# Moving the expert-dispatch split from four images to five, with the spare-row fill and dispatch pacing reworked on the GpSimd queue

A Trainium2 kernel in raw Bass, reviewed for correctness before it was run.

## The reference

~~~python
import numpy as np
import jax
import jax.numpy as jnp
def _softmax(x, axis=-1):
    return jax.nn.softmax(x, axis=axis)
def _gelu(x):
    return jax.nn.gelu(x, approximate=True)
def _silu(x):
    return jax.nn.silu(x)
def _sigmoid(x):
    return jax.nn.sigmoid(x)
def _layernorm(x, axis=-1, eps=1e-05):
    m = jnp.mean(x, axis=axis, keepdims=True)
    v = jnp.var(x, axis=axis, keepdims=True)
    return (x - m) / jnp.sqrt(v + eps)
def _scatter_add(tgt, idx, src, axis=0):
    return tgt.at[idx].add(src)
def _segment_sum(src, seg, n):
    return jax.ops.segment_sum(src, seg, n)
kernel_name = 'mk_conv_attn_hybrid_d2_conv_nhwc256_r2_6d79b2'
def setup_inputs(seed: int=0):
    np.random.seed(seed)
    _w = jnp.asarray
    def _rec_inputs():
        import jax
        import jax.numpy as jnp
        _gk = jax.random.key(seed)
        x = 7.22e-05 + 1 * jax.random.normal(jax.random.fold_in(_gk, 1), (8, 32, 32, 128), jnp.float32)
        return x
    x = _rec_inputs()
    def _L0_conv_setup():
        import jax, jax.numpy as jnp
        import numpy as np
        K = 3
        FILTERS = 128
        GC = 16
        G = FILTERS // GC
        key = jax.random.key(seed)
        ks = jax.random.split(key, 5)
        B, H, W, C = (8, 32, 32, FILTERS)
        red = FILTERS // 4
        x = jax.random.normal(ks[0], (B, H, W, C), dtype=jnp.float32)
        W1 = jax.random.normal(ks[1], (C, red), dtype=jnp.float32) * 0.05
        b1 = jnp.zeros((red,), dtype=jnp.float32)
        W2 = jax.random.normal(ks[2], (red, K * K * G), dtype=jnp.float32) * 0.05
        b2 = jnp.zeros((K * K * G,), dtype=jnp.float32)
        return {'x': x, 'W1': W1, 'b1': b1, 'W2': W2, 'b2': b2}
    _L0_conv_all = _L0_conv_setup()
    _L0_conv_in = {k: v for k, v in _L0_conv_all.items() if k in ('W1', 'b1', 'W2', 'b2')}
    del _L0_conv_all
    def _L1_attn_setup():
        import jax, jax.numpy as jnp
        import numpy as np
        B, N, DIM = (8, 4096, 128)
        HEADS, LOCAL_HEADS, WINDOW = (8, 1, 32)
        HD = DIM // HEADS
        MLP_HIDDEN = 512
        EPS = 1e-05
        def layer_norm(x, g, b):
            mu = jnp.mean(x, axis=-1, keepdims=True)
            var = jnp.var(x, axis=-1, keepdims=True)
            return (x - mu) * jax.lax.rsqrt(var + EPS) * g + b
        def look_around(t, pad_value=0.0):
            nw = t.shape[1]
            pads = [(0, 0), (1, 1)] + [(0, 0)] * (t.ndim - 2)
            p = jnp.pad(t, pads, constant_values=pad_value)
            return jnp.concatenate([p[:, i:i + nw] for i in range(3)], axis=2)
        def local_attn(q, k, v):
            b, n, d = q.shape
            nw = n // WINDOW
            scale = d ** (-0.5)
            bq = q.reshape(b, nw, WINDOW, d) * scale
            bk = look_around(k.reshape(b, nw, WINDOW, d))
            bv = look_around(v.reshape(b, nw, WINDOW, d))
            ticker = jnp.arange(n).reshape(1, nw, WINDOW)
            bq_k = look_around(ticker, pad_value=-1)
            pad_mask = (bq_k == -1)[:, :, None, :]
            dots = jnp.einsum('bnie,bnje->bnij', bq, bk)
            dots = jnp.where(pad_mask, -1000000000.0, dots)
            attn = jax.nn.softmax(dots, axis=-1)
            out = jnp.einsum('bnij,bnje->bnie', attn, bv)
            return out.reshape(b, n, d)
        def linear_attn(q, k, v):
            d = q.shape[-1]
            qs = jax.nn.softmax(q, axis=-1) * d ** (-0.5)
            ks = jax.nn.softmax(k, axis=-2)
            ctx = jnp.einsum('bhnd,bhne->bhde', ks, v)
            return jnp.einsum('bhnd,bhde->bhne', qs, ctx)
        key = jax.random.key(seed)
        ks = jax.random.split(key, 8)
        s = 0.02
        return {'x': jax.random.normal(ks[0], (B, N, DIM), jnp.float32), 'norm1_g': jnp.ones((DIM,), jnp.float32), 'norm1_b': jnp.zeros((DIM,), jnp.float32), 'Wq': jax.random.normal(ks[1], (DIM, DIM), jnp.float32) * s, 'Wkv': jax.random.normal(ks[2], (DIM, DIM), jnp.float32) * s, 'Wproj': jax.random.normal(ks[3], (DIM, DIM), jnp.float32) * s, 'bproj': jnp.zeros((DIM,), jnp.float32), 'norm2_g': jnp.ones((DIM,), jnp.float32), 'norm2_b': jnp.zeros((DIM,), jnp.float32), 'W1': jax.random.normal(ks[4], (MLP_HIDDEN, DIM), jnp.float32) * s, 'b1': jnp.zeros((MLP_HIDDEN,), jnp.float32), 'W2': jax.random.normal(ks[5], (DIM, MLP_HIDDEN), jnp.float32) * s, 'b2': jnp.zeros((DIM,), jnp.float32)}
    _L1_attn_all = _L1_attn_setup()
    _L1_attn_in = {k: v for k, v in _L1_attn_all.items() if k in ('norm1_g', 'norm1_b', 'Wq', 'Wkv', 'Wproj', 'bproj', 'norm2_g', 'norm2_b', 'W1', 'b1', 'W2', 'b2')}
    del _L1_attn_all
    def _L1_ffn_setup():
        import jax, jax.numpy as jnp
        import numpy as np
        N_EXPERTS = 8
        TOP_K = 2
        key = jax.random.key(seed)
        ks = jax.random.split(key, 5)
        B, T, C, E, H = (8, 1024, 128, 8, 341)
        scale = 1.0 / np.sqrt(C)
        return {'x': jax.random.normal(ks[0], (B, T, C), dtype=jnp.float32), 'router_w': jax.random.normal(ks[1], (E, C), dtype=jnp.float32) * scale, 'w1': jax.random.normal(ks[2], (E, H, C), dtype=jnp.float32) * scale, 'w2': jax.random.normal(ks[3], (E, C, H), dtype=jnp.float32) * (1.0 / np.sqrt(H)), 'w3': jax.random.normal(ks[4], (E, H, C), dtype=jnp.float32) * scale}
    _L1_ffn_all = _L1_ffn_setup()
    _L1_ffn_in = {k: v for k, v in _L1_ffn_all.items() if k in ('router_w', 'w1', 'w2', 'w3')}
    del _L1_ffn_all
    return {'x': x, 'L0_conv_W1': _L0_conv_in['W1'], 'L0_conv_b1': _L0_conv_in['b1'], 'L0_conv_W2': _L0_conv_in['W2'], 'L0_conv_b2': _L0_conv_in['b2'], 'L1_attn_norm1_g': _L1_attn_in['norm1_g'], 'L1_attn_norm1_b': _L1_attn_in['norm1_b'], 'L1_attn_Wq': _L1_attn_in['Wq'], 'L1_attn_Wkv': _L1_attn_in['Wkv'], 'L1_attn_Wproj': _L1_attn_in['Wproj'], 'L1_attn_bproj': _L1_attn_in['bproj'], 'L1_attn_norm2_g': _L1_attn_in['norm2_g'], 'L1_attn_norm2_b': _L1_attn_in['norm2_b'], 'L1_attn_W1': _L1_attn_in['W1'], 'L1_attn_b1': _L1_attn_in['b1'], 'L1_attn_W2': _L1_attn_in['W2'], 'L1_attn_b2': _L1_attn_in['b2'], 'L1_ffn_router_w': _L1_ffn_in['router_w'], 'L1_ffn_w1': _L1_ffn_in['w1'], 'L1_ffn_w2': _L1_ffn_in['w2'], 'L1_ffn_w3': _L1_ffn_in['w3']}
def reference(x, L0_conv_W1, L0_conv_b1, L0_conv_W2, L0_conv_b2, L1_attn_norm1_g, L1_attn_norm1_b, L1_attn_Wq, L1_attn_Wkv, L1_attn_Wproj, L1_attn_bproj, L1_attn_norm2_g, L1_attn_norm2_b, L1_attn_W1, L1_attn_b1, L1_attn_W2, L1_attn_b2, L1_ffn_router_w, L1_ffn_w1, L1_ffn_w2, L1_ffn_w3):
    import jax
    import jax.numpy as jnp
    def _L0_conv_ref(x, W1, b1, W2, b2):
        import jax, jax.numpy as jnp
        import numpy as np
        K = 3
        FILTERS = 128
        GC = 16
        G = FILTERS // GC
        b, h, w, c = x.shape
        kk = K * K
        wgt = jnp.einsum('bhwc,cd->bhwd', x, W1) + b1
        wgt = jnp.einsum('bhwd,de->bhwe', wgt, W2) + b2
        wgt = wgt.transpose(0, 3, 1, 2).reshape(b, G, 1, kk, h, w)
        pad = (K - 1) // 2
        xp = jnp.pad(x, ((0, 0), (pad, K - 1 - pad), (pad, K - 1 - pad), (0, 0)))
        patches = jnp.stack([xp[:, i:i + h, j:j + w, :] for i in range(K) for j in range(K)], axis=3)
        out = patches.reshape(b, h, w, kk * c).transpose(0, 3, 1, 2).reshape(b, G, GC, kk, h, w)
        out = jnp.einsum('bgokhw,bgckhw->bgchw', wgt, out)
        out = out.reshape(b, FILTERS, h, w).transpose(0, 2, 3, 1)
        return out
    def _L1_attn_ref(x, norm1_g, norm1_b, Wq, Wkv, Wproj, bproj, norm2_g, norm2_b, W1, b1, W2, b2):
        import jax, jax.numpy as jnp
        import numpy as np
        B, N, DIM = (8, 4096, 128)
        HEADS, LOCAL_HEADS, WINDOW = (8, 1, 32)
        HD = DIM // HEADS
        MLP_HIDDEN = 512
        EPS = 1e-05
        def layer_norm(x, g, b):
            mu = jnp.mean(x, axis=-1, keepdims=True)
            var = jnp.var(x, axis=-1, keepdims=True)
            return (x - mu) * jax.lax.rsqrt(var + EPS) * g + b
        def look_around(t, pad_value=0.0):
            nw = t.shape[1]
            pads = [(0, 0), (1, 1)] + [(0, 0)] * (t.ndim - 2)
            p = jnp.pad(t, pads, constant_values=pad_value)
            return jnp.concatenate([p[:, i:i + nw] for i in range(3)], axis=2)
        def local_attn(q, k, v):
            b, n, d = q.shape
            nw = n // WINDOW
            scale = d ** (-0.5)
            bq = q.reshape(b, nw, WINDOW, d) * scale
            bk = look_around(k.reshape(b, nw, WINDOW, d))
            bv = look_around(v.reshape(b, nw, WINDOW, d))
            ticker = jnp.arange(n).reshape(1, nw, WINDOW)
            bq_k = look_around(ticker, pad_value=-1)
            pad_mask = (bq_k == -1)[:, :, None, :]
            dots = jnp.einsum('bnie,bnje->bnij', bq, bk)
            dots = jnp.where(pad_mask, -1000000000.0, dots)
            attn = jax.nn.softmax(dots, axis=-1)
            out = jnp.einsum('bnij,bnje->bnie', attn, bv)
            return out.reshape(b, n, d)
        def linear_attn(q, k, v):
            d = q.shape[-1]
            qs = jax.nn.softmax(q, axis=-1) * d ** (-0.5)
            ks = jax.nn.softmax(k, axis=-2)
            ctx = jnp.einsum('bhnd,bhne->bhde', ks, v)
            return jnp.einsum('bhnd,bhde->bhne', qs, ctx)
        b, n, c = x.shape
        h = layer_norm(x, norm1_g, norm1_b)
        q = h @ Wq.T
        kv = h @ Wkv.T
        split_heads = lambda t: t.reshape(b, n, HEADS, HD).transpose(0, 2, 1, 3)
        q, k, v = (split_heads(q), split_heads(kv), split_heads(kv))
        lq, gq = (q[:, :LOCAL_HEADS], q[:, LOCAL_HEADS:])
        lk, gk = (k[:, :LOCAL_HEADS], k[:, LOCAL_HEADS:])
        lv, gv = (v[:, :LOCAL_HEADS], v[:, LOCAL_HEADS:])
        lout = local_attn(lq.reshape(b * LOCAL_HEADS, n, HD), lk.reshape(b * LOCAL_HEADS, n, HD), lv.reshape(b * LOCAL_HEADS, n, HD)).reshape(b, LOCAL_HEADS, n, HD)
        gout = linear_attn(gq, gk, gv)
        attn = jnp.concatenate([lout, gout], axis=1)
        y = attn.transpose(0, 2, 1, 3).reshape(b, n, c) @ Wproj.T + bproj
        x = x + y
        h2 = layer_norm(x, norm2_g, norm2_b)
        m = jax.nn.gelu(h2 @ W1.T + b1, approximate=False) @ W2.T + b2
        return x + m
    def _L1_ffn_ref(x, router_w, w1, w2, w3):
        import jax, jax.numpy as jnp
        import numpy as np
        N_EXPERTS = 8
        TOP_K = 2
        B, T, C = x.shape
        flat = x.reshape(-1, C)
        logits = flat @ router_w.T
        probs = jax.nn.softmax(logits, axis=-1)
        topk_probs, topk_idx = jax.lax.top_k(probs, TOP_K)
        topk_probs = topk_probs / (jnp.sum(topk_probs, axis=-1, keepdims=True) + 1e-09)
        onehot = jax.nn.one_hot(topk_idx, N_EXPERTS, dtype=flat.dtype)
        gates = jnp.einsum('nk,nke->ne', topk_probs, onehot)
        h1 = jnp.einsum('nc,ehc->neh', flat, w1)
        h3 = jnp.einsum('nc,ehc->neh', flat, w3)
        h = jax.nn.silu(h1) * h3
        y = jnp.einsum('neh,ech->nec', h, w2)
        out = jnp.einsum('ne,nec->nc', gates, y)
        return out.reshape(B, T, C)
    def _gn(v, G=32, eps=1e-05):
        B_, H_, W_, C_ = v.shape
        g = v.reshape(B_, H_, W_, G, C_ // G)
        m = jnp.mean(g, axis=(1, 2, 4), keepdims=True)
        s = jnp.var(g, axis=(1, 2, 4), keepdims=True)
        return ((g - m) / jnp.sqrt(s + eps)).reshape(v.shape)
    def _ln_c(v, eps=1e-06):
        m = jnp.mean(v, axis=-1, keepdims=True)
        s = jnp.var(v, axis=-1, keepdims=True)
        return (v - m) / jnp.sqrt(s + eps)
    def _ln_t(v, eps=1e-05):
        m = jnp.mean(v, axis=-1, keepdims=True)
        s = jnp.var(v, axis=-1, keepdims=True)
        return (v - m) / jnp.sqrt(s + eps)
    def _to_tokens(v):
        B_, H_, W_, C_ = v.shape
        return v.reshape(B_, H_ * W_, C_)
    def _from_tokens(t, like):
        return t.reshape(like.shape)
    x = x + _L0_conv_ref(_gn(x), L0_conv_W1, L0_conv_b1, L0_conv_W2, L0_conv_b2)
    t = _to_tokens(x)
    t = t + _L1_attn_ref(_ln_t(t), L1_attn_norm1_g, L1_attn_norm1_b, L1_attn_Wq, L1_attn_Wkv, L1_attn_Wproj, L1_attn_bproj, L1_attn_norm2_g, L1_attn_norm2_b, L1_attn_W1, L1_attn_b1, L1_attn_W2, L1_attn_b2)
    t = t + _L1_ffn_ref(_ln_t(t), L1_ffn_router_w, L1_ffn_w1, L1_ffn_w2, L1_ffn_w3)
    x = _from_tokens(t, x)
    return x
_drawn_inputs = setup_inputs
def setup_inputs(seed=0):
    import zlib
    import numpy as np
    out = dict(_drawn_inputs(seed))
    spreads = {'L0_conv_b1': (0.0, 0.1),
     'L0_conv_b2': (0.0, 0.1),
     'L1_attn_norm1_g': (1.0, 0.6),
     'L1_attn_norm1_b': (0.0, 0.8),
     'L1_attn_bproj': (0.0, 0.1),
     'L1_attn_norm2_g': (1.0, 0.6),
     'L1_attn_norm2_b': (0.0, 2.0),
     'L1_attn_b1': (0.0, 0.341),
     'L1_attn_b2': (0.0, 0.1)}
    factors = {'L1_attn_Wq': 8.0, 'L1_attn_Wkv': 8.0, 'L1_attn_Wproj': 8.0}
    for name, (base, spread) in spreads.items():
        noise = np.random.default_rng([zlib.crc32(name.encode()), seed]).standard_normal(out[name].shape)
        drawn = base * np.exp(spread * noise) if base else spread * noise
        out[name] = jnp.asarray(drawn.astype(out[name].dtype))
    for name, factor in factors.items():
        out[name] = (out[name] * factor).astype(out[name].dtype)
    return out
~~~

## The kernel before

This version passed the check below.

Parts that the change does not touch are left out, as marked.

~~~python
from contextlib import ExitStack
import numpy as np
import concourse.bass as bass
from concourse import mybir
F32 = mybir.dt.float32
F32R = mybir.dt.float32r
ALU = mybir.AluOpType
ACT = mybir.ActivationFunctionType
AX = mybir.AxisListType
P = 128
BATCH, SIDE = 8, 32
PIX = SIDE * SIDE
TOK = BATCH * PIX
TILES = TOK // P
BT = PIX // P
CHUNK = 512
CT = CHUNK // P
TAPS, GROUPS, GCH = 9, 8, 16
RED = P // 4
HEADS, HD, WIN = 8, 16, 32
SPAN = P + 2 * WIN
MLP = 512
EXPERTS, HID = 8, 341
HT = [(k * P, min(P, HID - k * P)) for k in range((HID + P - 1) // P)]
HTP = HT[:-1] + [(HT[-1][0], HT[-1][1] + HID % 2)]
PADI = SIDE + 2
NEG = -1.0e30
C_ID, C_GN, C_HEAD, C_MASK = 0, P, 2 * P, 3 * P
C_HI, C_LO = C_MASK + 3 * SPAN, C_MASK + 3 * SPAN + 1
C_IOTA = C_LO + 1
C_PLACE = C_IOTA + EXPERTS
C_UPPER = C_PLACE + EXPERTS
COLS = 144
C_ONES = C_UPPER + P
C_COL = C_ONES + P
C_NAME = C_COL + COLS
C_SPARE = C_NAME + TILES
FIRST = 4
SEGS = 3 * EXPERTS + 1
C_SEG = C_SPARE + EXPERTS
C_SEGC = C_SEG + 9 * SEGS
C_SEGE = C_SEGC + 3
C_END = C_SEGE + P
C_ALL = C_END + TAPS * P
ER = 8
SLOTS = 2 * TILES + EXPERTS
CAP = TOK + P
ROW = P + 2
EMPTY = EXPERTS * CAP
HIDP = HID + HID % 2
def constants():
    c = np.zeros((P, C_ALL), np.float32)
    p = np.arange(P)
    c[p, C_ID + p] = 1.0
    c[:, C_GN:C_GN + P] = (p[:, None] // 4 == p[None, :] // 4) * 0.25
    for t in range(TAPS):
# ... lines 57 to 72 left out
    c[:, C_NAME:C_NAME + TILES] = 2 * ((tile // CT * P)[None, :] * CT + p[:, None] * CT + (tile % CT)[None, :])
    c[:, C_SPARE:C_SPARE + EXPERTS] = 2 * TOK + P * np.arange(EXPERTS)[None, :] + p[:, None]
    g = np.arange(SEGS)
    row, of = g // EXPERTS, g % EXPERTS
# ... lines 77 to 97 left out
def conv_attn_moe(nc, x, w_red, b_red, w_tap, b_tap, n1g, n1b, wq, wkv, wproj, bproj,
# ... lines 99 to 101 left out
    with ExitStack() as ctx:
        def sb(name, shape, dt=F32, scope=ctx):
            return scope.enter_context(nc.sbuf_tensor(name, shape, dt))
        def ps(name, shape, scope=ctx):
            return scope.enter_context(nc.psum_tensor(name, shape, F32))
        def sem(name, scope=ctx):
            return scope.enter_context(nc.semaphore(name))
        cst = sb("cst", [P, C_END])
        ident = cst[:, C_ID:C_ID + P]
        eps5 = sb("eps5", [P, 1])
        tok = sb("tok", [P, TILES, P])
# ... lines 113 to 139 left out
        with ExitStack() as ph:
# ... lines 141 to 169 left out
            with nc.Block() as block:
                @block.sync
                def _(sp):
                    sp.dma_start(cst[:, :], consts[:, 0:C_END]).then_inc(loaded, 16)
                    for k, w in enumerate((wq, wkv, wproj)):
                        sp.dma_start(rawq[:, k, :], w).then_inc(loaded, 16)
# ... lines 176 to 205 left out
                def _(pe):
# ... lines 207 to 213 left out
                    pe.wait_ge(high, 1)
                    pe.matmul(banks[len(groups)][:, 0:P], rawq[0:HD, 1, :], wprojT[0:HD, :], start=True, stop=True).then_inc(turned, 1)
                @block.vector
                def _(dve):
# ... lines 218 to 223 left out
                    dve.wait_ge(tap_step, 2)
                    dve.tensor_scalar(lo_t[:, :], lo_t[:, :], cst[:, C_LO:C_LO + 1], None, ALU.mult).then_inc(tap_step, 1)
                    dve.wait_ge(tap_step, 3)
                    dve.scalar_tensor_tensor(rawt[:, :], hi_t[:, :].bitcast(F32), cst[:, C_HI:C_HI + 1], lo_t[:, :],
# ... lines 228 to 238 left out
                    for g, (_, pieces) in enumerate(groups):
# ... lines 240 to 249 left out
                        else:
                            dve.tensor_copy(dst, src).then_inc(emptied, 1)
                    dve.wait_ge(turned, len(groups) + 1)
                    dve.tensor_copy(wvwT[:, :], banks[len(groups)][:, 0:P])
        with ExitStack() as ph:
            HALF = 2
            STEPS = HALF * TAPS
# ... lines 257 to 260 left out
            SEQ = (0, 2, 4, 6, 8, 1, 3, 5, 7)
            TB = 2
            QUAD = P // 4
            ROUNDS = (tuple(enumerate((0, 2, 4, 6))), tuple(enumerate((2, 4, 6, 8))), tuple(enumerate((1, 3, 5, 7))))
            NR = len(ROUNDS)
            LAST_ROUND = {0: 1, 2: 2, 4: 2, 6: 2, 8: 2, 1: 3, 3: 3, 5: 3, 7: 3}
# ... lines 267 to 278 left out
            S = {name: sem("c_" + name, ph) for name in
# ... lines 280 to 283 left out
            TURN_AT = (13, 4)
            T0_AT = (15, 6)
            CHAIN = 6
# ... lines 287 to 304 left out
            with nc.Block() as block:
# ... lines 306 to 314 left out
                def _(pe):
                    def step(n, s, has):
# ... lines 317 to 339 left out
                        def average(of, value, result):
                            w(pe, of, n + 2)
                            pe.matmul(misc[:, 0:1], cst[:, C_GN:C_GN + P], value[:, :], start=True, stop=True).then_inc(S[result], 1)
                        def reduce(h):
                            w(pe, "normed", HALF * (n + 2))
# ... lines 345 to 372 left out
                def _(act):
                    act.preload_act_table(ACT.Sqrt)
                    def step(n, s, has):
# ... lines 376 to 381 left out
                        def normalise(h):
                            w(act, "gvec", n + 2)
                            act.activation(norm[1 - s][:, 1 + 16 * h:17 + 16 * h, 1:1 + SIDE],
                                           xcm[h][:, :].rearrange("p (h w) -> p h w", w=SIDE), ACT.Identity,
                                           bias=gshift[:, 0:1], scale=grstd[:, 0:1]).then_inc(S["normed"], 1)
                        def reduced_high(h):
                            w(act, "reduced", HALF * (n + 1) + h + 1)
# ... lines 389 to 555 left out
        W_LOADS = 4 * EXPERTS
        with ExitStack() as ph:
# ... lines 558 to 583 left out
            ORDER = [(2, "PT0"), (1, "EKT0"), (1, "EKT1"), (0, "HT0"), (0, "HT1"), (1, "QST0"), (1, "QST1"), (2, "PT1"),
                     (0, "QK0"), (0, "QK1"), (1, "S0"), (1, "S1"), (1, "CTX"), (2, "PT2"), (2, "PT3"), (0, "QK2"), (0, "QK3"),
                     (1, "S2"), (1, "S3"), (1, "MIX"), (0, "VW0"), (0, "VW1"), (0, "VW2"), (2, "Y0"), (0, "KT0"), (0, "KT1"), (2, "Y1")]
            JOBS = [[name for part, name in ORDER if part == which] for which in range(3)]
            PART = {name: part for part, name in ORDER}
            BY_ACT = [["HT0", "HT1", "VW0", "VW1", "VW2", "KT0", "KT1"], ["EKT0", "EKT1", "QST0", "QST1"], ["PT0", "PT1", "PT2", "PT3"]]
            BY_DVE = [["QK0", "QK1", "QK2", "QK3"], ["S0", "S1", "CTX", "S2", "S3", "MIX"], ["Y0", "Y1"]]
            S = {name: sem("a_" + name, ph) for name in
# ... lines 592 to 611 left out
            with nc.Block() as block:
# ... lines 613 to 894 left out
                def _(dve):
# ... lines 896 to 910 left out
                    def norm(i, c):
                        if i >= 2:
                            done(dve, f"HT{c}", i - 2)
                        for j in range(c * CT, (c + 1) * CT):
                            t = i * BT + j
                            ins = dve.tensor_scalar(ht[i % 2][:, j, :], tok[:, t, :], sc_c[:, t:t + 1], sc_d[:, t:t + 1], ALU.mult, ALU.add)
                        ins.then_inc(S["ht_ready"], 1)
                    def step(n, image):
                        new, now, old = image(0), image(1), image(2)
# ... lines 920 to 1010 left out
                        if new is not None:
                            q_sum(2)
                            q_sum(3)
                        if n + 2 < BATCH:
                            norm(n + 2, 0)
                            norm(n + 2, 1)
# ... lines 1017 to 1025 left out
                    norm(0, 1)
                    for n in range(-1, BATCH + 1):
                        step(n, at_step(n))
                    dve.drain()
                    dve.tensor_tensor(mean[:, :], bst[:, :, 1], bst[:, :, 4], ALU.add)
                    dve.tensor_tensor(var[:, :], bst[:, :, 2], bst[:, :, 5], ALU.add)
                    link(dve.tensor_tensor(half[:, :], bst[:, :, 1], bst[:, :, 4], ALU.subtract))
                    link(dve.scalar_tensor_tensor(half[:, :], half[:, :], 0.25, half[:, :], ALU.mult, ALU.mult))
                    link(dve.scalar_tensor_tensor(var[:, :], var[:, :], 1.0 / P, half[:, :], ALU.mult, ALU.add))
                    inverse_root(dve, link, var, half, guess, sc_c2[:, :])
                    link(dve.scalar_tensor_tensor(sc_d2[:, :], mean[:, :], -0.5, sc_c2[:, :], ALU.mult, ALU.mult))
        early.close()
        w1H, w1L, w3H, w3L = [sb(n, [P, EXPERTS * HIDP], F32R) for n in ("w1H", "w1L", "w3H", "w3L")]
        gates = sb("gates", [P, TILES, 2])
        best = sb("best", [P, TILES, EXPERTS])
        base = sb("base", [P, COLS], mybir.dt.int32)
        expert = sb("expert", [P, COLS], mybir.dt.int32)
        expert_f = sb("expert_f", [P, COLS])
        NX = 4
        hx = [sb(f"hx{r}", [P, BT, ROW]) for r in range(NX)]
        didx = [sb(f"didx{r}", [P, BT, 2], mybir.dt.uint32) for r in range(NX)]
        dispatched = [sem(f"dispatched{r}") for r in range(NX)]
        filled = sem("filled")
        MORE = [(j, k) for j in range(4) for k in range(2)]
        tail = sb("tail", [P, EXPERTS], mybir.dt.int32)
        ex = res[:, 40:44, :].rearrange("p k c -> p (k c)").rearrange("p (t e) -> p t e", e=EXPERTS)
        spare = res[:, 44:53, :].rearrange("p k c -> p (k c)")[:, 0:EXPERTS * ROW].rearrange("p (e c) -> p e c", c=ROW)
        def dispatch(pool, b, j, k):
            pool.indirect_dma_start(xs, bass.IndirectOffsetOnAxis(didx[b % NX][:, j, k:k + 1], 0),
                                    hx[b % NX][:, j, :], None).then_inc(dispatched[b % NX], 16)
        with ExitStack() as ph:
            CHUNKS, UPS = TOK // CHUNK, MLP // P
            BF16 = mybir.dt.bfloat16
            ht = [sb(f"mht{s}", [P, CT, P], scope=ph) for s in range(2)]
            hh = [sb(f"mhh{s}", [P, CHUNK], F32R, scope=ph) for s in range(2)]
            hl = [sb(f"mhl{s}", [P, CHUNK], F32R, scope=ph) for s in range(2)]
            gv = [sb(f"mgv{s}", [P, UPS, CHUNK], scope=ph) for s in range(2)]
            tbn = sb("mbn", [P, BT, 6], scope=ph)
            mean, half, var = [sb(n, [P, BT], scope=ph) for n in ("mmean", "mhalf", "mvar")]
            guess = sb("mguess", [P, BT], mybir.dt.int32, scope=ph)
            rstd = [sb(f"mrstd{s}", [P, BT], scope=ph) for s in range(2)]
            shift = [sb(f"mshift{s}", [P, BT], scope=ph) for s in range(2)]
# ... lines 1068 to 1090 left out
            S = {name: sem("m_" + name, ph) for name in
                 ("ht_ready", "ht_turned", "h_full", "h_low", "up", "gelu", "down", "t1", "stats", "fold", "hx_ready",
                  "names", "x_turned", "hc_ready", "logit", "top", "chosen", "ranked", "spot", "placed_", "counted", "chain",
                  "set_up", "over", "w2_loaded", "w_turned", "w_out", "w_low",
                  "tiles_ready", "segs", "inside_ready", "table")}
            FOLD, TOP, SPOT = 16, 6, 3
            STEP0, STEPS = -3, CHUNKS + 3
            raw2 = res[:, 0:22, :].rearrange("p k c -> p (k c)")[:, 0:EXPERTS * HID].rearrange("p (e h) -> p e h", h=HID)
            RAW2_TILES = 22
# ... lines 1100 to 1104 left out
            W_STEPS = {n: [3 * (n + 3) + k for k in range(3) if 3 * (n + 3) + k < 2 * EXPERTS] for n in range(-3, 3)}
            W_STEPS.update({2 * k + 4: [2 * EXPERTS + k] for k in range(EXPERTS)})
            WHOLES = [hx[r][:, k * 3:(k + 1) * 3, :].rearrange("p j c -> p (j c)")[:, 0:HIDP] for r in (2, 3) for k in range(2)]
            route_of = {2 * b + 3: b for b in range(BATCH)}
            rank_of = {2 * b + 4: b for b in range(BATCH)}
            fold_of = {2 * b + 2: b for b in range(BATCH)}
            BACKS = []
            for n in range(STEP0, STEPS):
# ... lines 1113 to 1128 left out
            with nc.Block() as block:
# ... lines 1130 to 1134 left out
                def _(pe):
# ... lines 1136 to 1236 left out
                    def table():
# ... lines 1238 to 1250 left out
                        pe.matmul(base_out, where[:, :], inside[:, :], start=True, stop=True)
                        pe.matmul(expert_out, cst[0:SEGS, C_SEGE:C_SEGE + P], inside[:, :], start=True, stop=True).then_inc(S["table"], 1)
                    w(pe, "set_up", 1)
                    for n in range(STEP0, STEPS - 1):
# ... lines 1255 to 1258 left out
                def _(act):
                    act.preload_act_table(ACT.Gelu)
                    def weights_out(g):
                        _, dst, low = groups[g]
                        w(act, "w_turned", g + 1)
                        if low is not None:
                            w(act, "w_low", g - len(WHOLES) + 1)
                            act.activation(WHOLES[g % len(WHOLES)], backb[:, 0:HIDP], ACT.Copy)
                            act.activation(dst, backb[:, 0:HIDP], ACT.Copy).then_inc(S["w_out"], 1)
                        else:
# ... lines 1269 to 1280 left out
                    def rows(m):
# ... lines 1282 to 1284 left out
                        w(act, "fold", FOLD * (b + 1))
                        if b >= NX:
                            act.wait_ge(dispatched[b % NX], 16 * 2 * BT * (b // NX))
                        for j in range(m % 2 * CT, m % 2 * CT + CT):
                            ins = act.activation(hx[b % NX][:, j, 0:P], tok[:, b * BT + j, :], ACT.Identity,
                                                 bias=shift[b % 2][:, j:j + 1], scale=rstd[b % 2][:, j:j + 1])
                        ins.then_inc(S["hx_ready"], 1)
                    def turned(m):
                        w(act, "x_turned", m + 1)
# ... lines 1294 to 1312 left out
                            turned(2 * route + 1)
                        if has(1):
                            gelu(n + 1, 2)
                            gelu(n + 1, 3)
                        for g in mine[2:]:
                            weights_out(g)
                        if n in fold_of:
                            rows(2 * fold_of[n])
                            rows(2 * fold_of[n] + 1)
                    act.preload_act_table(ACT.Exp)
                    w(act, "over", 1)
                    act.activation(ex[:, :, :], ex[:, :, :], ACT.Exp)
                @block.gpsimd
                def _(pool):
                    def weights_low(g):
                        _, dst, low = groups[g]
                        w(pool, "w_out", g + 1)
                        pool.tensor_tensor(low, WHOLES[g % len(WHOLES)], dst.bitcast(F32), ALU.subtract).then_inc(S["w_low"], 1)
                    AHEAD, NORM_PAIRS = 8, 26
                    def norm(m, j):
                        if j == 0:
                            w(pool, "ht_turned", m - 1)
                        t = m * CT + j
                        ins = pool.tensor_scalar(ht[m % 2][:, j, :], res[:, t, :], sc_c2[:, t:t + 1], sc_d2[:, t:t + 1], ALU.mult, ALU.add)
                        if j == CT - 1:
                            ins.then_inc(S["ht_ready"], 1)
                    for m in range(AHEAD):
                        for j in range(CT):
                            norm(m, j)
                        for g in W_STEPS[m - 3] if m - 3 < 3 else []:
                            if g < 2 * EXPERTS:
                                weights_low(g)
                    def normed(pairs):
                        return min((CHUNKS - AHEAD) * CT, pairs * (CHUNKS - AHEAD) * CT // NORM_PAIRS)
                    def landed(b, j, k):
                        if j + k:
                            pool.wait_ge(dispatched[b % NX], 16 * (2 * BT * (b // NX) + 2 * j + k))
                    for b in range(FIRST):
                        w(pool, "hx_ready", 2 * b + 2)
                        w(pool, "names", b + 1)
                        w(pool, "placed_", b + 1)
                        for j in range(BT):
                            for t in range(normed(b * BT + j), normed(b * BT + j + 1)):
                                norm(AHEAD + t // CT, t % CT)
                            for k in range(2):
                                if b * BT + j >= NORM_PAIRS:
                                    landed(b, j, k)
                                dispatch(pool, b, j, k)
                    w(pool, "placed_", FIRST + 1)
                    w(pool, "hx_ready", 2 * FIRST + 2)
                    w(pool, "names", FIRST + 1)
                    for j, k in MORE:
                        landed(FIRST, j, k)
                        dispatch(pool, FIRST, j, k)
                @block.vector
                def _(dve):
                    dve.tensor_copy(upper[:, :], cst[:, C_UPPER:C_UPPER + P])
                    dve.tensor_copy(ones[:, :], cst[:, C_ONES:C_ONES + P])
                    dve.memset(ahead[0][:, :], 0.0)
                    dve.drain()
                    dve.sem_inc(S["set_up"], 1)
                    def fold(b):
                        r = b % 2
                        done = [FOLD * b]
                        def link(ins):
                            ins.then_inc(S["fold"], 1)
                            done[0] += 1
                            w(dve, "fold", done[0])
                        w(dve, "stats", 2 * b + 2)
                        w(dve, "hx_ready", 2 * (b - 1))
                        dve.tensor_tensor(mean[:, :], tbn[:, :, 1], tbn[:, :, 4], ALU.add)
                        dve.tensor_tensor(var[:, :], tbn[:, :, 2], tbn[:, :, 5], ALU.add)
# ... lines 1385 to 1389 left out
                    def top(b):
# ... lines 1391 to 1407 left out
                        dve.tensor_tensor(one[r][:, :, :, :],
                                          cst[:, C_IOTA:C_IOTA + EXPERTS].rearrange("p (a b e) -> p a b e", a=1, b=1)
                                          .to_broadcast([P, BT, 2, EXPERTS]),
                                          bidf[:, :, :].rearrange("p j (k a) -> p j k a", a=1).to_broadcast([P, BT, 2, EXPERTS]),
                                          ALU.is_equal).then_inc(S["top"], 1)
                        if b >= NX:
                            dve.wait_ge(dispatched[b % NX], 16 * 2 * BT * (b // NX))
                        dve.tensor_copy(hx[b % NX][:, :, P], cst[:, C_NAME + b * BT:C_NAME + (b + 1) * BT])
                        dve.tensor_copy(hx[b % NX][:, :, P + 1], bidf[:, :, 1]).then_inc(S["names"], 1)
                        link(5)
                        w(dve, "ranked", b)
# ... lines 1419 to 1422 left out
                        dve.tensor_tensor(ahead[1 - r][:, :], ahead[r][:, :], asum[:, :], ALU.add)
                        if b == FIRST - 1:
                            dve.tensor_tensor(ahead_first[:, :], ahead[r][:, :], asum[:, :], ALU.add)
                    def spot(b):
                        r = b % 2
                        w(dve, "ranked", b + 1)
                        dve.tensor_tensor(place[:, :, :], rank_out.rearrange("p (j e) -> p j e", e=EXPERTS),
                                          cst[:, C_PLACE:C_PLACE + EXPERTS].rearrange("p (a e) -> p a e", a=1)
                                          .to_broadcast([P, BT, EXPERTS]), ALU.add).then_inc(S["spot"], 1)
                        w(dve, "spot", SPOT * b + 1)
# ... lines 1433 to 1435 left out
                        w(dve, "spot", SPOT * b + 2)
                        w(dve, "placed_", b)
                        dve.tensor_reduce(dsum[:, :, :], placed[:, :, :, :], AX.X, ALU.add).then_inc(S["spot"], 1)
                        w(dve, "spot", SPOT * b + 3)
                        if b >= NX:
                            dve.wait_ge(dispatched[b % NX], 16 * 2 * BT * (b // NX))
                        dve.tensor_copy(didx[b % NX][:, :, :], dsum[:, :, :]).then_inc(S["placed_"], 1)
                    def low(n):
                        w(dve, "h_full", n + 1)
# ... lines 1445 to 1455 left out
                    def step(n):
                        has = has_of(n)
                        if has(-1) and n < CHUNKS:
                            residual(n - 1)
                        if n in fold_of and n < CHUNKS:
                            fold(fold_of[n])
                        if has(2):
                            low(n + 2)
                        if n in rank_of:
                            spot(rank_of[n])
                        if n == CHUNKS - 1:
                            residual(n)
                            fold(fold_of[n + 1])
# ... lines 1469 to 1475 left out
                    def table():
                        dve.drain()
                        dve.sem_inc(S["chosen"], 1)
                        w(dve, "counted", 1)
                        dve.tensor_tensor(tail[:, :], count_out, cst[:, C_PLACE:C_PLACE + EXPERTS], ALU.add)
                        dve.tensor_scalar(count[:, 0:1], tiles_out[:, 0:1], 1.0 / P, -0.5 + 0.5 / P, ALU.mult, ALU.add)
                        link(dve.tensor_scalar(count[:, 1:2], tiles_out[:, 1:2], 1.0 / P, (P - 1.0) / P - 0.5 + 0.5 / P, ALU.mult, ALU.add))
                        link(dve.tensor_copy(whole[:, :], count[:, :]))
                        dve.tensor_copy(tiles[:, 0:1], whole[:, 0:1])
                        link(dve.tensor_tensor(rest[:, :], whole[:, 1:2], whole[:, 0:1], ALU.subtract))
                        link(dve.tensor_scalar(tiles[:, 1:2], rest[:, :], 1.0, None, ALU.min))
                        dve.tensor_tensor(tiles[:, 2:3], rest[:, :], tiles[:, 1:2], ALU.subtract).then_inc(S["tiles_ready"], 1)
                        w(dve, "segs", 1)
                        link(dve.tensor_tensor(seg[:, :], segs_out, cst[0:SEGS, C_SEGC:C_SEGC + 3], ALU.add))
                        dve.tensor_scalar(where[:, :], cst[0:SEGS, C_ONES:C_ONES + P], seg[:, 2:3], None, ALU.mult)
                        link(dve.tensor_scalar(over[:, :], cst[0:SEGS, C_COL:C_COL + COLS], seg[:, 1:2], None, ALU.is_ge))
                        dve.scalar_tensor_tensor(inside[:, :], cst[0:SEGS, C_COL:C_COL + COLS], seg[:, 0:1], over[:, :],
                                                 ALU.is_ge, ALU.subtract).then_inc(S["inside_ready"], 1)
                        w(dve, "table", 1)
                        link(dve.scalar_tensor_tensor(base_f[:, :], cst[:, C_COL:C_COL + COLS], float(P), base_out, ALU.mult, ALU.add))
                        dve.tensor_scalar(base[:, :], base_f[:, :], float(EMPTY + (EXPERTS - 1) * P), None, ALU.min)
                        dve.tensor_copy(expert_f[:, :], expert_out)
                        dve.tensor_copy(expert[:, :], expert_out)
                    for n in range(STEP0, STEPS - 2):
                        step(n)
                    w(dve, "ht_ready", CHUNKS)
                    dve.memset(spare[:, :, 0:P], 0.0)
                    dve.memset(spare[:, :, P + 1:ROW], -1.0)
                    dve.tensor_copy(spare[:, :, P], cst[:, C_SPARE:C_SPARE + EXPERTS])
                    step(STEPS - 2)
                    table()
                    dve.tensor_tensor(ex[:, :, :], best[:, :, :], best[:, :, 0:1].to_broadcast([P, TILES, EXPERTS]),
                                      ALU.subtract).then_inc(S["over"], 1)
                    step(STEPS - 1)
                    dve.drain()
        with ExitStack() as ph:
            R, RY = ER, 2 * ER
            FREE = 6
            xg = [sb(f"xg{r}", [P, ROW], scope=ph) for r in range(R)]
            sidx = [sb(f"sidx{r}", [P, 1], mybir.dt.uint32, scope=ph) for r in range(RY)]
            xh = [sb(f"xh{r}", [P, P], F32R, scope=ph) for r in range(2)]
            xl = [sb(f"xl{r}", [P, P], F32R, scope=ph) for r in range(2)]
            sl = [sb(f"sl{r}", [P, HIDP], scope=ph) for r in range(2)]
            hm = [sb(f"hm{r}", [P, HIDP], scope=ph) for r in range(2)]
            hmt = [sb(f"hmt{r}", [P, len(HT), P], scope=ph) for r in range(2)]
            yt = [sb(f"yt{r}", [P, P], scope=ph) for r in range(RY)]
            rsum = sb("rsum", [P, TILES], scope=ph)
            YR, CHUNKS = 8, TOK // CHUNK
            y = [res[:, r * 2 * CT:(r + 1) * 2 * CT, :].rearrange("p (j k) c -> p j k c", k=2) for r in range(YR)]
            arrived = [sem(f"arrived{r}", ph) for r in range(YR)]
            stored = [sem(f"stored{r}", ph) for r in range(YR)]
            mixed_t = mixed[0:2 * TOK, :].rearrange("(n p j k) c -> n p j k c", p=P, j=CT, k=2)
            S = {name: sem("e_" + name, ph) for name in
                 ("x_turned", "x_high", "x_low", "h1", "h3", "silu", "h_ready", "h_turned", "ht_ready", "y", "y_ready", "y_free",
                  "place_picked", "gate", "first", "scaled", "both")}
            loaded = [sem(f"xg_loaded{r}", ph) for r in range(R)]
            scattered = [sem(f"scattered{r}", ph) for r in range(RY)]
            xb, hb, yb = banks[0], banks[1], banks[2:4]
            h1b, h3b = banks[4:6], banks[6:8]
            SURE = FIRST * BT * 2 - (EXPERTS - 1)
            FULL = FIRST * BT * 2 + EXPERTS
            EARLY = FIRST * BT // CT
            ADD_AT = SLOTS - EARLY * CT
            LOAD_AT = ADD_AT + 2
            remaining = [(b, j, k) for b in range(FIRST, BATCH) for j in range(BT) for k in range(2)][len(MORE):]
            def w(eng, name, n):
                if n >= 0:
                    eng.wait_ge(S[name], n + 1)
            with nc.Block() as block:
                @block.sync
                def _(sp):
                    def all_dispatched(images):
                        for r in range(min(NX, images)):
                            sp.wait_ge(dispatched[r], 16 * 2 * BT * len(range(r, images, NX)))
                    def all_scattered(slots):
                        for r in range(RY):
                            sp.wait_ge(scattered[r], 16 * len(range(r, slots, RY)))
                    def load(c):
                        if c >= YR:
                            sp.wait_ge(S["both"], c - YR + 1)
                        sp.dma_start(y[c % YR][:, :, :, :], mixed_t[c]).then_inc(arrived[c % YR], 16)
                    def store(c):
                        sp.wait_ge(S["both"], c + 1)
                        sp.dma_start(out_t[:, c * CT:(c + 1) * CT, :], tok[:, c * CT:(c + 1) * CT, :]).then_inc(stored[c % YR], 16)
                    all_dispatched(FIRST)
                    for n in range(SLOTS):
                        if n >= LOAD_AT and (n - LOAD_AT) % CT == 0:
                            c = (n - LOAD_AT) // CT
                            if c == 0:
# ... lines 1565 to 1568 left out
                        if n == SURE:
                            all_dispatched(BATCH)
                            sp.wait_ge(filled, 16 * (EXPERTS + 1))
                        w(sp, "x_turned", n - R)
# ... lines 1573 to 1575 left out
                        if n == R:
                            sp.dma_start(xs[EMPTY:EMPTY + EXPERTS * P, :].rearrange("(e p) c -> p e c", p=P), spare[:, :, :]).then_inc(filled, 16)
                        if n in range(R, R + EXPERTS):
                            a = sp.value_load(tail[0:1, n - R:n - R + 1], min_val=0, max_val=EMPTY - P)
                            sp.dma_start(xs[bass.ds(a, P), :], spare[:, n - R, :]).then_inc(filled, 16)
                    done = (SLOTS - 1 - LOAD_AT) // CT + 1
                    for c in range(done, EARLY):
# ... lines 1583 to 1585 left out
                    all_scattered(SLOTS)
                    for c in range(EARLY, CHUNKS):
                        load(c)
                    for c in range(EARLY - 2, EARLY):
                        store(c)
                    for r in range(YR):
                        sp.wait_ge(stored[r], 16 * len(range(r, CHUNKS, YR)))
                @block.gpsimd
                def _(pool):
                    def scatter(n):
                        w(pool, "place_picked", n)
                        w(pool, "y_ready", n)
                        pool.indirect_dma_start(mixed, bass.IndirectOffsetOnAxis(sidx[n % RY][:, :], 0), yt[n % RY][:, :], None
                                                ).then_inc(scattered[n % RY], 16)
                        if n >= FREE:
                            pool.wait_ge(scattered[(n - FREE) % RY], 16 * ((n - FREE) // RY + 1))
                            pool.sem_inc(S["y_free"], 1)
                    def add(c):
                        pool.wait_ge(S["first"], c + 1)
                        pool.wait_ge(S["scaled"], c + 1)
                        t1 = tok[:, c * CT:(c + 1) * CT, :]
                        pool.tensor_tensor(t1, t1, y[c % YR][:, :, 1, :], ALU.add).then_inc(S["both"], 1)
                    pool.sem_inc(S["y_free"], RY)
                    LEAD = 6
                    for d in remaining[:LEAD]:
                        dispatch(pool, *d)
                    for n in range(SLOTS):
                        if LEAD + n < len(remaining):
                            dispatch(pool, *remaining[LEAD + n])
                        scatter(n)
                        if n > ADD_AT and (n - ADD_AT) % CT == 0:
                            add((n - ADD_AT) // CT - 1)
                    for r in range(RY):
                        pool.wait_ge(scattered[r], 16 * len(range(r, SLOTS, RY)))
                    for c in range(EARLY - 1, CHUNKS):
                        add(c)
                @block.tensor
                def _(pe):
                    AHEAD = 4
                    held = [pe.alloc_register(f"expert{k}") for k in range(AHEAD)]
                    def pick(n):
                        pe.reg_load(held[n % AHEAD], expert[0:1, n:n + 1])
                    def expert_of(n):
                        return pe.snap(held[n % AHEAD], min_val=0, max_val=EXPERTS - 1)
                    def turn_x(n):
                        pe.wait_ge(loaded[n % R], 16 * (n // R + 1))
# ... lines 1632 to 1645 left out
                    def turn_h(n):
                        w(pe, "h_ready", n)
                        w(pe, "ht_ready", n - 1)
                        for k, (a, m) in enumerate(HT):
                            ins = pe.transpose(hb[0:m, k * P:(k + 1) * P], hm[n % 2][:, a:a + m], ident)
                        ins.then_inc(S["h_turned"], 1)
                    def back(n):
                        e = expert_of(n)
                        w(pe, "ht_ready", n)
                        w(pe, "y_ready", n - 2)
                        for k, (a, m) in enumerate(HT):
                            c = bass.ds((e * len(HT) + k) * P, P)
                            ins = pe.matmul(yb[n % 2][:, 0:P], hmt[n % 2][0:m, k, :], w2T[0:m, c], start=(k == 0), stop=(k == len(HT) - 1))
                        ins.then_inc(S["y"], 1)
                    for n in range(-3, SLOTS):
# ... lines 1661 to 1671 left out
                def _(act):
# ... lines 1673 to 1711 left out
                    for r in range(YR):
                        act.wait_ge(stored[r], 16 * len(range(r, CHUNKS, YR)))
                @block.vector
                def _(dve):
# ... lines 1716 to 1724 left out
                    def keep_h(n):
                        w(dve, "h_turned", n)
                        w(dve, "y", n - 2)
                        dve.tensor_copy(hmt[n % 2][:, 0:2, :], hb[:, 0:2 * P].rearrange("p (k c) -> p k c", c=P))
                        dve.tensor_copy(hmt[n % 2][0:HT[2][1], 2, :], hb[0:HT[2][1], 2 * P:3 * P]).then_inc(S["ht_ready"], 1)
                    GATES_AT = ADD_AT - 16
                    def gates_part(k):
# ... lines 1732 to 1771 left out
_INPUTS = ["x", "L0_conv_W1", "L0_conv_b1", "L0_conv_W2", "L0_conv_b2", "L1_attn_norm1_g", "L1_attn_norm1_b",
           "L1_attn_Wq", "L1_attn_Wkv", "L1_attn_Wproj", "L1_attn_bproj", "L1_attn_norm2_g", "L1_attn_norm2_b",
           "L1_attn_W1", "L1_attn_b1", "L1_attn_W2", "L1_attn_b2", "L1_ffn_router_w", "L1_ffn_w1", "L1_ffn_w2", "L1_ffn_w3"]
def kernel(**inputs):
# ... lines 1776 to 1779 left out
    for name in _INPUTS:
        a = np.ascontiguousarray(inputs[name])
        arrays[f"in_{name}"] = a
        args.append(nc.dram_tensor(f"in_{name}", a.shape, mybir.dt.from_np(a.dtype), kind="ExternalInput").ap())
    arrays["in_consts"] = constants()
    args.append(nc.dram_tensor("in_consts", (P, C_ALL), F32, kind="ExternalInput").ap())
    args.append(nc.dram_tensor("xs", (EMPTY + EXPERTS * P, ROW), F32, kind="Internal").ap())
    args.append(nc.dram_tensor("mixed", (2 * TOK + EXPERTS * P, P), F32, kind="Internal").ap())
    args.append(nc.dram_tensor("out", (BATCH, SIDE, SIDE, P), F32, kind="ExternalOutput").ap())
# ... lines 1789 to 1792 left out
~~~

## The change

The change dispatches five whole images to the expert buffer during the MLP phase, instead of four and a half. The expert phase can then run more slots before it needs the last images, and can start the final adds earlier. The spare rows are now filled by GpSimd between dispatches, after its last normalisation, rather than by the vector engine near the end of the phase. The per-DMA landing waits are dropped, and the normalisations finish two pairs earlier.

~~~diff
--- before.py
+++ after.py
@@ -34,9 +34,9 @@
 C_ONES = C_UPPER + P
 C_COL = C_ONES + P
 C_NAME = C_COL + COLS
 C_SPARE = C_NAME + TILES
-FIRST = 4
+FIRST = 5
 SEGS = 3 * EXPERTS + 1
 C_SEG = C_SPARE + EXPERTS
 C_SEGC = C_SEG + 9 * SEGS
 C_SEGE = C_SEGC + 3
@@ -1045,9 +1045,8 @@
         hx = [sb(f"hx{r}", [P, BT, ROW]) for r in range(NX)]
         didx = [sb(f"didx{r}", [P, BT, 2], mybir.dt.uint32) for r in range(NX)]
         dispatched = [sem(f"dispatched{r}") for r in range(NX)]
         filled = sem("filled")
-        MORE = [(j, k) for j in range(4) for k in range(2)]
         tail = sb("tail", [P, EXPERTS], mybir.dt.int32)
         ex = res[:, 40:44, :].rearrange("p k c -> p (k c)").rearrange("p (t e) -> p t e", e=EXPERTS)
         spare = res[:, 44:53, :].rearrange("p k c -> p (k c)")[:, 0:EXPERTS * ROW].rearrange("p (e c) -> p e c", c=ROW)
         def dispatch(pool, b, j, k):
@@ -1327,9 +1326,9 @@
                     def weights_low(g):
                         _, dst, low = groups[g]
                         w(pool, "w_out", g + 1)
                         pool.tensor_tensor(low, WHOLES[g % len(WHOLES)], dst.bitcast(F32), ALU.subtract).then_inc(S["w_low"], 1)
-                    AHEAD, NORM_PAIRS = 8, 26
+                    AHEAD, NORM_PAIRS = 8, 24
                     def norm(m, j):
                         if j == 0:
                             w(pool, "ht_turned", m - 1)
                         t = m * CT + j
@@ -1343,28 +1342,22 @@
                             if g < 2 * EXPERTS:
                                 weights_low(g)
                     def normed(pairs):
                         return min((CHUNKS - AHEAD) * CT, pairs * (CHUNKS - AHEAD) * CT // NORM_PAIRS)
-                    def landed(b, j, k):
-                        if j + k:
-                            pool.wait_ge(dispatched[b % NX], 16 * (2 * BT * (b // NX) + 2 * j + k))
                     for b in range(FIRST):
                         w(pool, "hx_ready", 2 * b + 2)
                         w(pool, "names", b + 1)
                         w(pool, "placed_", b + 1)
                         for j in range(BT):
-                            for t in range(normed(b * BT + j), normed(b * BT + j + 1)):
+                            q = b * BT + j
+                            for t in range(normed(q), normed(q + 1)):
                                 norm(AHEAD + t // CT, t % CT)
                             for k in range(2):
-                                if b * BT + j >= NORM_PAIRS:
-                                    landed(b, j, k)
                                 dispatch(pool, b, j, k)
-                    w(pool, "placed_", FIRST + 1)
-                    w(pool, "hx_ready", 2 * FIRST + 2)
-                    w(pool, "names", FIRST + 1)
-                    for j, k in MORE:
-                        landed(FIRST, j, k)
-                        dispatch(pool, FIRST, j, k)
+                            if q >= NORM_PAIRS and (q - NORM_PAIRS) % 2 == 0:
+                                pool.memset(spare[:, (q - NORM_PAIRS) // 2, 0:P], 0.0)
+                    pool.memset(spare[:, :, P + 1:ROW], -1.0)
+                    pool.tensor_copy(spare[:, :, P], cst[:, C_SPARE:C_SPARE + EXPERTS])
                 @block.vector
                 def _(dve):
                     dve.tensor_copy(upper[:, :], cst[:, C_UPPER:C_UPPER + P])
                     dve.tensor_copy(ones[:, :], cst[:, C_ONES:C_ONES + P])
@@ -1497,14 +1490,11 @@
                         dve.tensor_copy(expert_f[:, :], expert_out)
                         dve.tensor_copy(expert[:, :], expert_out)
                     for n in range(STEP0, STEPS - 2):
                         step(n)
-                    w(dve, "ht_ready", CHUNKS)
-                    dve.memset(spare[:, :, 0:P], 0.0)
-                    dve.memset(spare[:, :, P + 1:ROW], -1.0)
-                    dve.tensor_copy(spare[:, :, P], cst[:, C_SPARE:C_SPARE + EXPERTS])
                     step(STEPS - 2)
                     table()
+                    w(dve, "ht_ready", CHUNKS)
                     dve.tensor_tensor(ex[:, :, :], best[:, :, :], best[:, :, 0:1].to_broadcast([P, TILES, EXPERTS]),
                                       ALU.subtract).then_inc(S["over"], 1)
                     step(STEPS - 1)
                     dve.drain()
@@ -1536,9 +1526,9 @@
             FULL = FIRST * BT * 2 + EXPERTS
             EARLY = FIRST * BT // CT
             ADD_AT = SLOTS - EARLY * CT
             LOAD_AT = ADD_AT + 2
-            remaining = [(b, j, k) for b in range(FIRST, BATCH) for j in range(BT) for k in range(2)][len(MORE):]
+            remaining = [(b, j, k) for b in range(FIRST, BATCH) for j in range(BT) for k in range(2)]
             def w(eng, name, n):
                 if n >= 0:
                     eng.wait_ge(S[name], n + 1)
             with nc.Block() as block:
@@ -1605,9 +1595,9 @@
                         pool.wait_ge(S["scaled"], c + 1)
                         t1 = tok[:, c * CT:(c + 1) * CT, :]
                         pool.tensor_tensor(t1, t1, y[c % YR][:, :, 1, :], ALU.add).then_inc(S["both"], 1)
                     pool.sem_inc(S["y_free"], RY)
-                    LEAD = 6
+                    LEAD = 4
                     for d in remaining[:LEAD]:
                         dispatch(pool, *d)
                     for n in range(SLOTS):
                         if LEAD + n < len(remaining):
~~~

## The check

The check is the build for the chip, then a run in the instruction-level simulator with its race detector on. The run must end, and the outputs must be finite and agree with the reference within bounds. The ways it can end:

A. it passes
B. a data race: two accesses to the same memory (SBUF, PSUM or DRAM) that nothing orders, a PSUM bank conflict among them
C. a semaphore race: a wait that different increments can meet, or an increment or clear that is not ordered with a wait and can change what the wait sees
D. deadlock or hang: instructions wait on each other for ever, whether the build finds the cycle, the simulator stops, or the run times out
E. NaN or inf turns up in an output or on the way
F. wrong values: finite, but they differ from the reference by more than the check allows
G. a read of memory that was never written or still holds another tile's data, or an access out of bounds
H. the build refuses the kernel: no space, an operand or instruction that the hardware rules do not allow, or a check of the builder such as low-precision accumulation
I. the chip stops the program with an error

## The review, before the run

**Spare fill over `res` (the riskiest move).** `spare` is `res[:, 44:53]`, which lies in chunks 11 to 13. Pool now writes it from q = 24, in image 3, after only `placed_` ≥ 4. That is DVE step 10.

- **Pool's own reads.** `normed(24)` = 32, so every `norm` is issued before q = 24. `norm(15, 0)` waits for `ht_turned` ≥ 14. PE turns chunk 13 only after its norm has completed, so the reads of tiles 44–55 are finished.
- **A residual read by DVE.** `residual(11)` runs at step 12. If it read `res`, the fill would destroy its input. Its body is not shown, but `raw2` occupies `res[:, 0:22]` and the first w2 group is turned at step 4. `residual(5)` runs at step 6. If residual read `res`, a load placed early enough would already have corrupted the passing version, and one that waited for `residual(5)` would have blocked PE. The residual therefore appears to use `tok` and PSUM only.
- **Coverage.** q = 24, 26, …, 38 gives indices 0..7. Columns P and P+1 are written afterwards, so nothing stays unwritten.
- **Reader.** SP reads `spare` at slots 8..15 of the next block. Pool's last writes carry no semaphore, so the order rests on the end of the Block. ACT's final `Exp` on `ex` also ends there with no drain. This is the least trusted place.

**`ex`.** It covers tiles 40–43. `w(dve, "ht_ready", CHUNKS)` still precedes its write.

**Normalisation pacing.** With 24 pairs, 10, 21 and 32 norms are issued by the ends of images 0, 1 and 2. That is never later than with 26, so PE is not starved. The opposite direction also holds:
- `dispatched[0..2]` ≥ 256 is first needed at steps 10, 12 and 14.

No cycle arises.

**Image 4 in `hx[0]`.** ACT and DVE wait for `dispatched[0]` ≥ 256 before overwriting `hx` and `didx`. Pool dispatches image 4 only after `hx_ready` 10, `names` 5 and `placed_` 5. Image 4's increments therefore cannot satisfy the 256 waits early.

**Landing waits removed.** They guarded no buffer, since reuse is covered by the totals. `all_dispatched(5)` asks for 512 on queue 0 and 256 on the others. `all_dispatched(8)` asks for 512 on all. Issued: 80 DMAs in the MLP phase plus 48 in `remaining`, which is 128. Only the totals of whole images are waited on; the Trainium skill's DMA page warns that a partial count can be filled by another DMA when several in flight share a semaphore.

**Slot table.** Five images give 10240 rows, or 80 tiles. The eight remainders sum to a multiple of 128 that is at most 896, so at least 73 tiles are whole, equal to `SURE`. Adding one partial per expert gives `FULL` = 88. `ahead_first` is taken at `b == FIRST - 1`, long before `table()`.

**Expert phase.**
- `EARLY` = 10, `ADD_AT` = 96, `LOAD_AT` = 98.
- `EARLY` now exceeds `YR` = 8, so `load(8)` at slot 130 and `load(9)` at slot 134 reuse y slots inside the loop. `load` already waits `both` ≥ c−7. `add(0)` runs at Pool slot 100 and needs nothing from slot 130.
- Pool adds 0..8 in the loop and 9..15 after it. `done` = 10, so SP's remainder range is empty.
- At slot 98 SP has issued loads through 97, while scatter 87 needs PE to look only about three slots ahead. A stall is possible there, but not a cycle.
- The last Pool dispatch is at slot 43, before SP's wait at 73.
- `filled` reaches 144 before any y load touches `spare`.

**Numerics.** Rows and sums are unchanged; only the slot order moves.

**Remaining doubt.** The hidden ACT and DVE parts of the expert phase might assume `EARLY` ≤ `YR`. They already handle chunks up to 15, so this is unlikely. Denser GpSimd DMA issue is a smaller concern.

Chances: A 0.81, B 0.07, C 0.02, D 0.04, E 0.01, F 0.02, G 0.01, H 0.01, I 0.01.

Forecast: A.

## The result

The version passed the check. It also gave the right result on a Trainium2 chip.

## An earlier try

An earlier version of this change failed with a data race:

~~~text
RaceCondition: Single-core race (core 0)
WRITE(res) without proper synchronization with prior op WRITE(res) which is Pool instruction #339, but this WRITE is only synchronized with Pool instructions through #324.
Prior Instruction I-6848 :  PL Memset out=[dt.float32@res_set+5632:[[8192, 128], [1, 130]]] mode=Const constant=0 
Current Instruction I-6949 :  PL Memset out=[dt.float32@res_set+5761:[[8192, 128], [130, 8]]] mode=Const constant=3212836864 
~~~

From that version to this one:

~~~diff
--- before.py
+++ after.py
@@ -1348,19 +1348,19 @@
                         w(pool, "names", b + 1)
                         w(pool, "placed_", b + 1)
                         for j in range(BT):
                             q = b * BT + j
                             for t in range(normed(q), normed(q + 1)):
                                 norm(AHEAD + t // CT, t % CT)
                             for k in range(2):
                                 dispatch(pool, b, j, k)
                             if q >= NORM_PAIRS and (q - NORM_PAIRS) % 2 == 0:
-                                pool.memset(spare[:, (q - NORM_PAIRS) // 2, :], 0.0)
+                                pool.memset(spare[:, (q - NORM_PAIRS) // 2, 0:P], 0.0)
                     pool.memset(spare[:, :, P + 1:ROW], -1.0)
                     pool.tensor_copy(spare[:, :, P], cst[:, C_SPARE:C_SPARE + EXPERTS])
                 @block.vector
                 def _(dve):
                     dve.tensor_copy(upper[:, :], cst[:, C_UPPER:C_UPPER + P])
                     dve.tensor_copy(ones[:, :], cst[:, C_ONES:C_ONES + P])
                     dve.memset(ahead[0][:, :], 0.0)
                     dve.drain()
                     dve.sem_inc(S["set_up"], 1)
~~~

## Which parts matter

Each of these was run through the same check:

- the change without its part at lines 1331 to 1349 (from `AHEAD, NORM_PAIRS = 8, 26`) of the kernel before: passed the check
- the change without its part at lines 1501 to 1507 (from `w(dve, "ht_ready", CHUNKS)`) of the kernel before: failed with a data race ("RaceCondition: Single-core race (core 0) / WRITE(res) without proper synchronization with prior op WRITE(res) which is Pool instruction #339, but this WRITE is only synchronized with Pool instructions through #334. / Prior Instruction I-6848 :  PL Memset out=[dt.float32@res_set+5632:[[8192, 128], [1, 128]]] mode=Const constant=0 ")

## Why

**The three spare writes on GpSimd.** The new fill is eight trips of `pool.memset(spare[:, (q - NORM_PAIRS) // 2, 0:P], 0.0)`, then `pool.memset(spare[:, :, P + 1:ROW], -1.0)`, then a copy into `spare[:, :, P]`. With P = 128 and ROW = 130 these cover columns 0–127, 129 and 128. No element is written twice, so the writes need no order among themselves.

The earlier try decides this point. It differed only in writing `spare[:, (q - NORM_PAIRS) // 2, :]`, all 130 columns. The tool reported two Pool memsets: one at `res_set+5632` with `[1, 130]`, one at `res_set+5761` with `[130, 8]`. 5632 is 44 × 128, the start of `spare`, so the first is row 0. 5761 is 129 further on, column P + 1. Both write that element, and the message has the second synchronized with Pool only through #324, short of the first write, #339. Program order on one queue did not count as an order.

**One engine owns the fill.** With the part at 1501–1507 left out, the vector engine's old fill stays beside GpSimd's, and the check reports a race on `res` against the Pool memset `[1, 128]` at the same address. The current instruction is not printed. The only extra writes to `res` in that run are the vector engine's old ones.

The numbers fit. The kept `w(dve, "ht_ready", CHUNKS)` reaches Pool's last `norm`, issued at q = 23. Two dispatches at q = 23, two at q = 24 and the first fill follow it. 334 + 5 is 339, if waits are not numbered. The old wait covers the norms but not the new fills, so deleting the old fill is essential.

**GpSimd's own reads before the fill.** `spare` spans 1040 elements from tile 44, so it ends in tile 52, chunk 13. `normed(24)` is 32, so all norms are issued before the first fill at q = 24. `norm(15, 0)` carries `w(pool, "ht_turned", m - 1)`, which is 14. Chunks 0–13 are then turned, so their norms have finished.

**Pacing.** With 24, q = 24, 26, …, 38 fill rows 0–7. Without the part at 1331–1349, `NORM_PAIRS` stays 26 and only q = 26 … 38 match. Row 7 is then never zeroed, yet the run passed. Its old contents are `res` data that earlier norms read. The likely reason is that spare rows are scattered past `2 * TOK`, which `mixed_t` never reads. That pass shows the check does not depend on this row's zeros. It does not show that the fill was complete.

**Counts.** 80 dispatches in the MLP phase plus 48 in `remaining` make 128, or 32 on each of four semaphores. The final wait asks for 512 on each. `SURE` is 80 − 7 = 73 and `FULL` is 88. `EARLY` = 10 now exceeds `YR` = 8, so `load(8)` at slot 130 waits for `both` ≥ 1. `add(0)` supplies it at Pool slot 100, which needs nothing that SP issues from slot 130 on.

**Not settled.** No run restored the `landed` calls, dropped the moved `ht_ready` wait, or tried `FIRST` = 5 with another `LEAD`. The moved wait may already be implied by the vector engine's earlier waits. The body of `residual` is among the lines left out, and what the builder does at the end of a Block is not printed. That the block end orders GpSimd's unsignalled last writes before SP's reads is supported by the passing runs, not by printed code.

## On a chip

This version gave the right result on a Trainium2 chip, for the inputs and timings of that run; others stay open. The Trainium skill's GPSIMD page says consecutive Pool instructions do not synchronise the Q7 cores with each other, but here each core writes its own partitions in every spare write and the columns are disjoint. Whether the earlier try's overlapping fill would misbehave on silicon was not run.

## The review in hindsight

The forecast was right. The steps that decided it were tracing the new fill against the norms through `ht_turned` ≥ 14, and working out the totals 128, 73 and 88, the slot-130 load and the slot-100 add. The runs contradict none of these. The place named as least trusted, the block end before SP reads `spare`, held.

There is one real gap. Under Coverage the review says "Columns P and P+1 are written afterwards, so nothing stays unwritten." It checks that every column is written but not that none is written twice. No wait among GpSimd's fill writes was found to cover an earlier one, so disjointness is what keeps them free of a race, and the earlier try failed on exactly that. The closing line is the `0:P` slice in the memset, set against `P + 1:ROW` and `P`. The conclusion was unaffected because the slice is right.

The review also did not ask what happens if the old vector-engine fill survives, and for this version, which deletes it, it did not have to. The run with that part left out shows this to be the other essential half of the move.

## What to carry to other kernels

When a fill is split into several instructions on one queue with no wait between them, check that the pieces are disjoint as well as complete; in the earlier try the race detector did not take program order on GpSimd as ordering two overlapping writes. When work moves to another engine, check that the old writer is gone, because a wait that covered the new engine's earlier reads need not cover its new writes. A passing run does not prove a padding fill complete: the variant with `NORM_PAIRS` at 26 skipped one row of zeros and still passed.
